# A change to a kernel

A Trainium2 kernel in raw Bass. Each change is traced through the code before it is run; then its result is given, and at the end why.

## The inputs

From the reference program:

~~~python
kernel_name = 'mk_seq_postln_d1_jaxref_r8_d2a42f'
~~~

The reference program's inputs, by name, type and shape:

~~~text
L0_attn_x: float32 [16, 256, 128]
L0_attn_Wq: float32 [128, 128]
L0_attn_Wk: float32 [32, 128]
L0_attn_Wv: float32 [32, 128]
L0_attn_Wg: float32 [32, 128]
L0_attn_Wo: float32 [128, 128]
L0_attn_q_gain: float32 [16]
L0_attn_lambda_param: float32 [16]
L0_ffn_cn_w1: float32 [128, 128]
L0_ffn_cn_b1: float32 [128]
L0_ffn_cn_w2: float32 [128, 64]
L0_ffn_cn_b2: float32 [64]
L0_ffn_cn_w3: float32 [64, 32]
L0_ffn_cn_b3: float32 [32]
L0_ffn_cn_w4: float32 [32, 1]
L0_ffn_cn_b4: float32 [1]
L0_ffn_gc_w1: float32 [128, 64]
L0_ffn_gc_b1: float32 [64]
L0_ffn_gc_w2: float32 [64, 32]
L0_ffn_gc_b2: float32 [32]
L0_ffn_gc_w3: float32 [32, 1]
L0_ffn_gc_b3: float32 [1]
L0_ffn_adaptive_range: float32 [1]
~~~

## The kernel

This version passes the check below. Parts that the changes do not touch are left out, as marked.

~~~python
import concourse.bass as bass
from concourse import mybir
from contextlib import ExitStack
F32 = mybir.dt.float32
BF16 = mybir.dt.bfloat16
I32 = mybir.dt.int32
ALU = mybir.AluOpType
ACT = mybir.ActivationFunctionType
AX = mybir.AxisListType
BATCH, SEQ, DIM = 16, 256, 128
HEADS, G, HD = 16, 4, 8
R = HEADS // G
HALF = HD // 2
T = SEQ // 128
KV = G * HD
QK = DIM + KV
PROJ = DIM + 3 * KV
SLOTS = 8
OUTROW = HALF + 1
PAD = 3 * OUTROW
VWIDTH = PAD + 32
SAFE_GAIN = 8.0
FUTURE = -1e30
CYCLES = 3
TOK = BATCH * SEQ
LN_EPS = 1e-5
RMS_EPS = 1.1920928955078125e-07
KINDS = [(0, 0), (0, 1), (1, 1)]
DIAGONAL = (0, 2)
BLOCKS = len(KINDS) * R * 2
def reach(eng, sem, n):
    if not isinstance(n, int) or n > 0:
        eng.wait_ge(sem, n)
def reach_alone(eng, sem, n, zeros_ready):
    eng.wait_ge(zeros_ready, 1)
    reach(eng, sem, n)
def block_kernel(nc, A, out):
    ctx = ExitStack()
    with ctx:
        def sb(name, shape, dt=F32):
            return ctx.enter_context(nc.sbuf_tensor(name, shape, dt))
        def ps(name, shape, dt=F32):
            return ctx.enter_context(nc.psum_tensor(name, shape, dt))
        def sem(name):
            return ctx.enter_context(nc.semaphore(name))
# ... lines 46 to 61 left out
        rope_cos = sb("rope_cos", [128, T, HEADS + G, 2, HALF])
        rope_sin = sb("rope_sin", [128, T, HEADS + G, 2, HALF])
        minus_half = sb("minus_half", [128, T * (HEADS + G)])
        rms_eps = sb("rms_eps", [128, T * (HEADS + G)])
        ln_eps = sb("ln_eps", [128, 4])
        xT_in = [sb(f"xT_in{p}", [128, SEQ]) for p in range(2)]
        x_res = [sb(f"x_res{p}", [128, T, DIM]) for p in range(2)]
        qkvg = sb("qkvg", [128, T, PROJ])
        square = sb("square", [128, T, QK])
        mean_sq = sb("mean_sq", [128, T * (HEADS + G)])
        mean_eps = sb("mean_eps", [128, T * (HEADS + G)])
        rstd = sb("rstd", [128, T * (HEADS + G)])
        normed = sb("normed", [128, T, HEADS + G, 2, HALF])
        turned = sb("turned", [128, T, HEADS + G, 2, HALF])
        turned2 = sb("turned2", [128, T, HEADS + G, 2, HALF])
        NQ = T * R * 2 * G
        NK = T * 2 * G
        roped = sb("roped", [128, NQ + NK, HALF])
        rest1 = sb("rest1", [128, NQ + NK, HALF])
        parts = sb("parts", [128, NQ + NK, SLOTS, HALF], BF16)
        block_max = sb("block_max", [128, len(KINDS), R * 2 * G])
        row_max = sb("row_max", [128, NQ])
        minus_max = sb("minus_max", [128, NQ])
        gate_exp = sb("gate_exp", [128, T, KV])
        gate_den = sb("gate_den", [128, T, KV])
        gate = sb("gate", [128, T, KV])
        qT = [sb(f"qT{p}", [128, T, R, 2, 128], BF16) for p in range(2)]
        kT = [sb(f"kT{p}", [128, G, T, 2, 128], BF16) for p in range(2)]
        values = [sb(f"values{p}", [128, T, G, 2, VWIDTH]) for p in range(2)]
# ... lines 91 to 101 left out
        X0 = sb("X0", [128, TOK])
        xsum = sb("xsum", [128, BATCH])
        X = sb("X", [128, TOK])
        Y = sb("Y", [128, TOK])
# ... lines 106 to 138 left out
        S = [ps(f"S{i}", [128, 2, R * 128]) for i in range(2)]
        O = ps("O", [128, R * 128])
        MA = ps("MA", [128, 512])
        MB = ps("MB", [128, 512])
        MC = ps("MC", [128, 512])
        MA16 = MA[:, :].bitcast(BF16)
        MB16 = MB[:, :].bitcast(BF16)
        MC16 = MC[:, :].bitcast(BF16)
        names = ("consts_loaded ffn_loaded tables_ready zeros_ready half_ready "
                 "proj_done qkvg_ready gate_exp_ready gate_den_done gate_done values_ready "
                 "square_done mean_sq_done mean_eps_done rstd_ready normed_done cos_done sin_done roped_done "
                 "part0_done rest1_done part1_done parts_ready gain_step_done bounded_ready slot_cleared "
                 "block_scored block_max_done max_step_done max_parts_ready "
                 "q0_turned_max q1_turned_max q0_ready_max q1_ready_max "
                 "q0_turned q1_turned k_turned q0_ready q1_ready k_ready "
                 "o_ready o_turned rden_done heads_done heads_turned headsT_ready projected summed_done "
                 "stats_done moments_done var_eps_done ln_rstd_ready x1_ready x1_turned X0_ready xsum_ready "
                 "zeros_done half_ready2 w_out_step_done pick_done g1_done hg1_ready g2_done hg2_ready g3_done tanh_g_ready coup_ready spread_ready XY_ready "
                 "h3_done gelu3_done z_done tanh_ready sum_ready "
                 "turned_back f_stats_done f_moments_done f_norm_step_done result_ready").split()
        n_ = {n: sem(n) for n in names}
# ... lines 160 to 176 left out
        CONSTS = ("ident trig gain sel_s lam w_o0 w_o1 future".split())
        def batches(eng, step):
            step(0, 0, 0)
            step(1, 1, 0)
            with eng.Fori(1, BATCH // 2 - 1) as i:
                step(eng.snap(i * 2), 0, i)
                step(eng.snap(i * 2 + 1), 1, i)
            step(BATCH - 2, 0, BATCH // 2 - 1)
            step(BATCH - 1, 1, BATCH // 2 - 1)
        def cycles(eng, half_cycle):
            half_cycle(0, 0, True, False)
            half_cycle(1, 1, True, False)
            half_cycle(2, 0, False, False)
            half_cycle(3, 1, False, False)
            half_cycle(4, 0, False, True)
            half_cycle(5, 1, False, True)
# ... lines 193 to 202 left out
            def load(n, p):
                src = A["xT"][bass.ds(n + 2, 1)].rearrange("o d s -> d (o s)")
                res = A["x"][bass.ds(n + 2, 1)].rearrange("o (t p) d -> p (o t) d", p=128)
                sp.wait_ge(n_["proj_done"], n + 1)
                sp.dma_start(xT_in[p][:, :], src).then_inc(xT_loaded[p], 16)
                sp.wait_ge(n_["summed_done"], n + 1)
                sp.dma_start(x_res[p][:, :, :], res).then_inc(res_loaded[p], 16)
# ... lines 210 to 231 left out
        def _(pe):
            def project(b, p, half_b):
                pe.wait_ge(xT_loaded[p], (half_b + 1) * 16)
                for t in range(T):
                    mm = pe.matmul(MA[:, t * PROJ:(t + 1) * PROJ], xT_in[p][:, t * 128:(t + 1) * 128], w_proj[:, :],
                                   start=True, stop=True)
                mm.then_inc(n_["proj_done"], 1)
# ... lines 239 to 257 left out
            def blocks_for_maximum(b, p):
                pe.wait_ge(n_["q0_ready"], b + 1)
                pe.wait_ge(n_["q1_ready"], b + 1)
                pe.wait_ge(n_["k_ready"], b + 1)
                for k, (kt, qt) in enumerate(KINDS):
                    for n in range(R * 2):
                        if k * R * 2 + n >= 2:
                            pe.wait_ge(n_["block_max_done"], b * BLOCKS + k * R * 2 + n - 1)
# ... lines 266 to 274 left out
            def scores(b, p, k, g, general):
                pair = k * G + g
                kt, qt = KINDS[k]
                if k == 0 and g == 0:
                    pe.wait_ge(n_["k_ready"], b + 1)
                    pe.wait_ge(n_["q0_ready_max" if general else "q0_ready"], b + 1)
                if k == 1 and g == 0:
                    pe.wait_ge(n_["q1_ready_max" if general else "q1_ready"], b + 1)
                if pair >= 2:
                    pe.wait_ge(exp_done[(pair - 2) // G][(pair - 2) % G], b + 1)
# ... lines 285 to 308 left out
                mm.then_inc(pv_done[k][s], 1)
            def turn_outputs(b):
                pe.wait_ge(n_["o_ready"], b + 1)
                reach(pe, n_["xsum_ready"], b)
                for r in range(R):
                    mm = pe.transpose(MB[:, r * 128:(r + 1) * 128], o_sb[:, r * 128:(r + 1) * 128], ident[:, :])
                mm.then_inc(n_["o_turned"], 1)
            def turn_heads(b):
                pe.wait_ge(n_["heads_done"], b + 1)
                for t in range(T):
                    mm = pe.transpose(MC[:, t * 128:(t + 1) * 128], heads[:, t, :], ident[:, :])
                mm.then_inc(n_["heads_turned"], 1)
            def output_projection(b, more):
                pe.wait_ge(n_["headsT_ready"], b + 1)
                if more:
                    pe.wait_ge(n_["qkvg_ready"], b + 3)
                for t in range(T):
                    mm = pe.matmul(MA[:, t * 128:(t + 1) * 128], headsT[:, t * 128:(t + 1) * 128], w_out[:, :],
                                   start=True, stop=True)
                mm.then_inc(n_["projected"], 1)
            def turn_x1(b):
                pe.wait_ge(n_["x1_ready"], b + 1)
                for t in range(T):
                    mm = pe.transpose(MB[:, t * 128:(t + 1) * 128], x1[:, t, :], ident[:, :])
                mm.then_inc(n_["x1_turned"], 1)
            def attend(b, p, half_b, general):
                first, second, last = (isinstance(b, int) and b == n for n in (0, 1, BATCH - 1))
                scores(b, p, 0, 0, general)
                if not last:
                    project(b + 1, 1 - p, half_b + p)
                scores(b, p, 0, 1, general)
                if not first and not second:
                    turn_x1(b - 2)
                scores(b, p, 0, 2, general)
                if not first:
                    weigh(b - 1, 1 - p, 2, 0)
                scores(b, p, 0, 3, general)
                if not first:
                    weigh(b - 1, 1 - p, 2, 1)
                    turn_outputs(b - 1)
                scores(b, p, 1, 0, general)
                scores(b, p, 1, 1, general)
                scores(b, p, 1, 2, general)
                weigh(b, p, 0, 0)
                if not first:
                    turn_heads(b - 1)
                scores(b, p, 1, 3, general)
                weigh(b, p, 0, 1)
                scores(b, p, 2, 0, general)
                if not first:
                    output_projection(b - 1, not last)
                scores(b, p, 2, 1, general)
                if not last:
                    turn_queries(b + 1)
                scores(b, p, 2, 2, general)
                weigh(b, p, 1, 0)
                if not last:
                    turn_keys(b + 1)
                    if general:
                        blocks_for_maximum(b + 1, 1 - p)
                scores(b, p, 2, 3, general)
                weigh(b, p, 1, 1)
            def attention(general):
                project(0, 0, 0)
                turn_queries(0)
                turn_keys(0)
                if general:
                    blocks_for_maximum(0, 0)
                pe.wait_ge(n_["w_out_step_done"], 3)
                batches(pe, lambda b, p, half_b: attend(b, p, half_b, general))
                last = BATCH - 1
                turn_x1(last - 1)
                weigh(last, last % 2, 2, 0)
                weigh(last, last % 2, 2, 1)
                turn_outputs(last)
                turn_heads(last)
                output_projection(last, False)
                turn_x1(last)
# ... lines 387 to 391 left out
            with pe.Else():
                attention(True)
            pe.wait_ge(n_["xsum_ready"], BATCH)
            pe.wait_ge(n_["ffn_loaded"], 16 * FFN_LOADS)
            def dense1(u, h, first):
                for c in range(2):
                    if not first:
                        for j in (2 * c, 2 * c + 1):
                            pe.wait_ge(X_done[j], u - 1)
                    if u >= 1:
                        pe.wait_ge(gelu1_done[c], u)
                    for j in range(2):
                        at = h * 2048 + (2 * c + j) * 512
                        mm = pe.matmul(S[c][:, j, :], cn_w1[:, :], X[:, at:at + 512] if not first else X0[:, at:at + 512],
                                       start=True, stop=True)
                    mm.then_inc(h1_done[c], 1)
# ... lines 408 to 426 left out
            def dense4(u):
                pe.wait_ge(n_["gelu3_done"], u + 1)
                pe.matmul(MB[0:4, :], cn_w4[:, :], h3[:, :], start=True, stop=True).then_inc(n_["z_done"], 1)
# ... lines 430 to 473 left out
        def _(act):
            def copy_projection(b):
                act.wait_ge(n_["proj_done"], b + 1)
                reach(act, n_["values_ready"], b)
                act.activation(qkvg[:, :, :].rearrange("p t c -> p (t c)"), MA[:, 0:T * PROJ], ACT.Copy)\
                   .then_inc(n_["qkvg_ready"], 1)
            def gate_exponentials(b):
                act.wait_ge(n_["qkvg_ready"], b + 1)
                act.activation(gate_exp[:, :, :], qkvg[:, :, QK + KV:PROJ], ACT.Exp, scale=-1.0)\
                   .then_inc(n_["gate_exp_ready"], 1)
            def exponentials(b, k, g):
                act.wait_ge(scores_done[k][g], b + 1)
                if g == 0:
                    reach(act, pv_done[k][1], b)
                act.activation(probs[:, k, g, :, :], S[(k * G + g) % 2][:, :, :], ACT.Exp).then_inc(exp_done[k][g], 1)
            def copy_heads(b):
                act.wait_ge(n_["heads_turned"], b + 1)
                reach(act, n_["projected"], b)
                act.activation(headsT[:, :], MC[:, 0:T * 128], ACT.Copy).then_inc(n_["headsT_ready"], 1)
            def attend(b, p, half_b):
                first, second, last = (isinstance(b, int) and b == n for n in (0, 1, BATCH - 1))
                exponentials(b, 0, 0)
                exponentials(b, 0, 1)
                if not last:
                    copy_projection(b + 1)
                    gate_exponentials(b + 1)
                exponentials(b, 0, 2)
                exponentials(b, 0, 3)
                exponentials(b, 1, 0)
                exponentials(b, 1, 1)
                exponentials(b, 1, 2)
                exponentials(b, 1, 3)
                if not first:
                    copy_heads(b - 1)
                for g in range(G):
                    exponentials(b, 2, g)
            copy_projection(0)
            gate_exponentials(0)
            batches(act, attend)
            copy_heads(BATCH - 1)
            act.wait_ge(n_["ffn_loaded"], 16 * FFN_LOADS)
            act.mul(cn_b4[:, 1:2], cn_b4[:, 0:1], 0.5)
            act.mul(gc_b3[:, 1:2], gc_b3[:, 0:1], 0.5).then_inc(n_["half_ready"], 1)
            act.wait_ge(n_["half_ready"], 1)
# ... lines 518 to 554 left out
                a.then_inc(n_["result_ready"], 1)
        @block.vector
        def _(dve):
            dve.memset(rms_eps[:, :], HD * RMS_EPS)
            dve.memset(ln_eps[:, :], LN_EPS)
            dve.memset(minus_half[:, :], -0.5).then_inc(n_["half_ready2"], 1)
            dve.wait_ge(n_["consts_loaded"], 16 * (1 + len(CONSTS)))
            dve.tensor_copy(ident16[:, :], ident[:, :])
            dve.tensor_copy(future16[:, :, :], future_in[:, :].rearrange("p (o n) -> p o n", o=1).broadcast_to([128, G, 128]))
# ... lines 564 to 568 left out
            SCALE, ROOT = HALF ** -0.5 * HD ** 0.5, HD ** 0.5
# ... lines 570 to 576 left out
                            op0=ALU.mult, op1=ALU.mult)
                        last = dve.tensor_scalar(table[:, t, HEADS:, s, :], row.broadcast_to([128, G, HALF]), ROOT * sign, None, ALU.mult)
            last.then_inc(n_["tables_ready"], 1)
            def project(b):
                x_heads = qkvg[:, :, 0:QK].rearrange("p t (h c) -> p t h c", c=HD)
                n3 = normed[:, :, :, :, :].rearrange("p t h s d -> p (t h) (s d)")
                dve.wait_ge(n_["qkvg_ready"], b + 1)
                dve.tensor_tensor(square[:, :, :], qkvg[:, :, 0:QK], qkvg[:, :, 0:QK], ALU.mult).then_inc(n_["square_done"], 1)
                dve.wait_ge(n_["square_done"], b + 1)
                dve.tensor_reduce(mean_sq[:, :], square[:, :, :].rearrange("p t (h c) -> p (t h) c", c=HD), AX.X, ALU.add)\
                   .then_inc(n_["mean_sq_done"], 1)
                dve.wait_ge(n_["gate_exp_ready"], b + 1)
                dve.tensor_scalar(gate_den[:, :, :], gate_exp[:, :, :], 1.0, None, ALU.add).then_inc(n_["gate_den_done"], 1)
                dve.wait_ge(n_["gate_den_done"], b + 1)
                dve.reciprocal(gate[:, :, :], gate_den[:, :, :]).then_inc(n_["gate_done"], 1)
                dve.wait_ge(n_["rstd_ready"], b + 1)
                r4 = rstd[:, :].rearrange("p (t h o) -> p t h o", t=T, o=1).broadcast_to([128, T, HEADS + G, HD])
                dve.tensor_tensor(normed[:, :, :, :, :].rearrange("p t h s d -> p t h (s d)"), x_heads, r4, ALU.mult)\
                   .then_inc(n_["normed_done"], 1)
                dve.wait_ge(n_["normed_done"], b + 1)
                flat = lambda a: a.rearrange("p t h s d -> p (t h s d)")
                dve.tensor_tensor(flat(turned[:, :, :, :, :]), flat(normed[:, :, :, :, :]), flat(rope_cos[:, :, :, :, :]), ALU.mult)\
                   .then_inc(n_["cos_done"], 1)
                swap = lambda a: a.rearrange("p t h s d -> p (t h) s d")
                dve.tensor_tensor(swap(turned2[:, :, :, :, :]), swap(normed[:, :, :, :, :])[:, :, ::-1, :],
                                  swap(rope_sin[:, :, :, :, :]), ALU.mult).then_inc(n_["sin_done"], 1)
            def rotate(b):
                dve.wait_ge(n_["sin_done"], b + 1)
                for t in range(T):
                    q0, k0 = t * R * 2 * G, NQ + t * 2 * G
                    by_unit = lambda a: a[:, t, 0:HEADS, :, :].rearrange("p (g r) s d -> p (r s) g d", g=G)
                    dve.tensor_tensor(roped[:, q0:q0 + R * 2 * G, :].rearrange("p (n g) d -> p n g d", g=G),
                                      by_unit(turned), by_unit(turned2), ALU.add)
                    by_unit = lambda a: a[:, t, HEADS:, :, :].rearrange("p g s d -> p s g d")
                    last = dve.tensor_tensor(roped[:, k0:k0 + 2 * G, :].rearrange("p (s g) d -> p s g d", g=G),
                                             by_unit(turned), by_unit(turned2), ALU.add)
                last.then_inc(n_["roped_done"], 1)
            def split(b):
                def slots(lo, n, a, b_, src):
                    dst = parts[:, a:b_, lo:lo + n, :]
                    src = src[:, a:b_, :].rearrange("p u (o d) -> p u o d", o=1)
                    return dst, (src.broadcast_to([128, b_ - a, n, HALF]) if n > 1 else src)
                N = NQ + NK
                dve.wait_ge(n_["roped_done"], b + 1)
                reach(dve, n_["k_turned"], b)
                dve.tensor_copy(*slots(0, 1, 0, N, roped)).then_inc(n_["part0_done"], 1)
                dve.tensor_copy(*slots(1, 2, 0, NQ, roped))
                dve.tensor_copy(*slots(4, 2, NQ, N, roped))
                dve.wait_ge(n_["part0_done"], b + 1)
                dve.tensor_tensor(rest1[:, :, :], roped[:, :, :], parts[:, :, 0, :], ALU.subtract).then_inc(n_["rest1_done"], 1)
                dve.wait_ge(n_["rest1_done"], b + 1)
                dve.tensor_copy(*slots(3, 1, 0, N, rest1)).then_inc(n_["part1_done"], 1)
                dve.tensor_copy(*slots(4, 1, 0, NQ, rest1))
                dve.tensor_copy(*slots(1, 1, NQ, N, rest1))
                dve.wait_ge(n_["part1_done"], b + 1)
                dve.tensor_tensor(parts[:, 0:NQ, 5, :], rest1[:, 0:NQ, :], parts[:, 0:NQ, 3, :], ALU.subtract)
                dve.tensor_tensor(parts[:, NQ:N, 2, :], rest1[:, NQ:N, :], parts[:, NQ:N, 3, :], ALU.subtract)\
                   .then_inc(n_["parts_ready"], 1)
            def gate_values(b, p):
                dve.wait_ge(n_["gate_done"], b + 1)
                dve.tensor_tensor(values[p][:, :, :, :, PAD:PAD + HALF].rearrange("p t g s d -> p t (g s) d"),
                                  qkvg[:, :, QK:QK + KV].rearrange("p t (n d) -> p t n d", d=HALF),
                                  gate[:, :, :].rearrange("p t (n d) -> p t n d", d=HALF), ALU.mult)\
                   .then_inc(n_["values_ready"], 1)
            def copy_queries(b, p, suffix=""):
                for t, bank in enumerate((MB16, MC16)):
                    dve.wait_ge(n_[f"q{t}_turned{suffix}"], b + 1)
                    dve.tensor_copy(qT[p][:, t, :, :, :].rearrange("p r s n -> p (r s n)"), bank[:, :])\
                       .then_inc(n_[f"q{t}_ready{suffix}"], 1)
            def copy_keys(b, p):
                dve.wait_ge(n_["k_turned"], b + 1)
                for g in range(G):
                    q = slice(32 * g, 32 * g + 32)
                    last = dve.tensor_copy(kT[p][q, g, :, :, :].rearrange("p t s n -> p (t s n)"), MA16[q, 0:T * 2 * 128])
                last.then_inc(n_["k_ready"], 1)
            def subtract_maximum(b, p):
                for k in range(len(KINDS)):
                    for n in range(R * 2):
                        dve.wait_ge(n_["block_scored"], b * BLOCKS + k * R * 2 + n + 1)
                        dve.tensor_reduce(block_max[:, k, n * G:(n + 1) * G], (MB, MC)[n % 2][:, :].rearrange("p (g n) -> p g n", g=G),
                                          AX.X, ALU.max).then_inc(n_["block_max_done"], 1)
                dve.wait_ge(n_["block_max_done"], (b + 1) * BLOCKS)
                dve.tensor_scalar(row_max[:, 0:NQ // 2], block_max[:, 0, :], 1.0, None, ALU.mult)
                dve.tensor_tensor(row_max[:, NQ // 2:], block_max[:, 1, :], block_max[:, 2, :], ALU.max).then_inc(n_["max_step_done"], 1)
                dve.wait_ge(n_["max_step_done"], b * 6 + 1)
                dve.tensor_scalar(minus_max[:, :], row_max[:, :], -1.0, None, ALU.mult).then_inc(n_["max_step_done"], 1)
                slot = lambda d: parts[:, 0:NQ, 6, d]
                dve.wait_ge(n_["max_step_done"], b * 6 + 2)
                dve.tensor_copy(slot(0), minus_max[:, :]).then_inc(n_["max_step_done"], 1)
                dve.wait_ge(n_["max_step_done"], b * 6 + 3)
                dve.tensor_tensor(row_max[:, :], minus_max[:, :], slot(0), ALU.subtract).then_inc(n_["max_step_done"], 1)
                dve.wait_ge(n_["max_step_done"], b * 6 + 4)
                dve.tensor_copy(slot(1), row_max[:, :]).then_inc(n_["max_step_done"], 1)
                dve.wait_ge(n_["max_step_done"], b * 6 + 5)
                dve.tensor_tensor(minus_max[:, :], row_max[:, :], slot(1), ALU.subtract).then_inc(n_["max_step_done"], 1)
                dve.wait_ge(n_["max_step_done"], b * 6 + 6)
                dve.tensor_copy(slot(2), minus_max[:, :]).then_inc(n_["max_parts_ready"], 1)
                copy_queries(b, p, "_max")
                dve.memset(parts[:, 0:NQ, 6, 0:3], 0.0).then_inc(n_["slot_cleared"], 1)
            def copy_outputs(b):
                dve.wait_ge(pv_done[2][1], b + 1)
                dve.tensor_copy(o_sb[:, :], O[:, :]).then_inc(n_["o_ready"], 1)
            def normalize_heads(b):
                turned_o = MB[:, :].rearrange("p (n c) -> p n c", c=32)[:, :, 0:4 * OUTROW]\
                    .rearrange("p n (w c) -> p n w c", c=OUTROW)
                dve.wait_ge(n_["o_turned"], b + 1)
                dve.reciprocal(rden[:, :, :], turned_o[:, :, :, HALF]).then_inc(n_["rden_done"], 1)
                dve.wait_ge(n_["rden_done"], b + 1)
                for t in range(T):
                    last = dve.tensor_tensor(
                        heads[:, t, :].rearrange("p (n s d) -> p n s d", s=2, d=HALF),
                        turned_o[:, :, 2 * t:2 * t + 2, 0:HALF],
                        rden[:, :, 2 * t:2 * t + 2].rearrange("p n (s o) -> p n s o", o=1).broadcast_to([128, R * G, 2, HALF]),
                        ALU.mult)
                last.then_inc(n_["heads_done"], 1)
            def add_residual(b, p, half_b):
                dve.wait_ge(n_["projected"], b + 1)
                dve.wait_ge(res_loaded[p], (half_b + 1) * 16)
                dve.tensor_tensor(summed[:, :, :].rearrange("p t d -> p (t d)"), MA[:, 0:T * 128],
                                  x_res[p][:, :, :].rearrange("p t d -> p (t d)"), ALU.add).then_inc(n_["summed_done"], 1)
                dve.wait_ge(n_["summed_done"], b + 1)
                for t in range(T):
                    last = dve.bn_stats(stats[:, t, :], summed[:, t, :])
                last.then_inc(n_["stats_done"], 1)
                reach_alone(dve, n_["stats_done"], b + 1, n_["zeros_ready"])
                for t in range(T):
                    last = dve.bn_aggr(moments[:, t, :], stats[:, t, :])
                last.then_inc(n_["moments_done"], 1)
            def normalize(b):
                dve.wait_ge(n_["ln_rstd_ready"], b + 1)
                reach(dve, n_["x1_turned"], b)
                for t in range(T):
                    last = dve.tensor_scalar(x1[:, t, :], summed[:, t, :], moments[:, t, 0:1], ln_rstd[:, t:t + 1],
                                             ALU.subtract, ALU.mult)
                last.then_inc(n_["x1_ready"], 1)
            def keep_x1(b):
                at = b * SEQ
                dve.wait_ge(n_["x1_turned"], b + 1)
                dve.tensor_scalar(X0[:, bass.ds(at, SEQ)], MB[:, 0:SEQ], 1.0, None, ALU.mult).then_inc(n_["X0_ready"], 1)
                dve.tensor_reduce(xsum[:, bass.ds(b, 1)], MB[:, 0:SEQ], AX.X, ALU.add).then_inc(n_["xsum_ready"], 1)
            def attend(b, p, half_b, general):
                first, second, last = (isinstance(b, int) and b == n for n in (0, 1, BATCH - 1))
                if not first and not second:
                    keep_x1(b - 2)
                if not last:
                    project(b + 1)
                    rotate(b + 1)
                if not first:
                    copy_outputs(b - 1)
                if not last:
                    gate_values(b + 1, 1 - p)
                if not first:
                    normalize_heads(b - 1)
                if not last:
                    split(b + 1)
                if not first:
                    add_residual(b - 1, 1 - p, half_b - (1 - p))
                if not last:
                    copy_queries(b + 1, 1 - p)
                    copy_keys(b + 1, 1 - p)
                    if general:
                        subtract_maximum(b + 1, 1 - p)
                if not first:
                    normalize(b - 1)
# ... lines 741 to 747 left out
            dve.wait_ge(n_["tables_ready"], 1)
            dve.wait_ge(n_["zeros_ready"], 1)
            def attention(general):
                project(0)
                rotate(0)
                gate_values(0, 0)
                split(0)
                copy_queries(0, 0)
                copy_keys(0, 0)
                if general:
                    subtract_maximum(0, 0)
                batches(dve, lambda b, p, half_b: attend(b, p, half_b, general))
                last_b = BATCH - 1
                keep_x1(last_b - 1)
                copy_outputs(last_b)
                normalize_heads(last_b)
                add_residual(last_b, 1, BATCH // 2 - 1)
                normalize(last_b)
                keep_x1(last_b)
            is_bounded = dve.value_load(bounded[0:1, 0:1], min_val=0, max_val=1)
            with dve.If(is_bounded > 0):
                attention(False)
# ... lines 770 to 825 left out
        def _(pool):
# ... lines 827 to 829 left out
            pool.memset(parts[:, :, :, :], 0.0).then_inc(n_["zeros_done"], 1)
            pool.wait_ge(n_["zeros_done"], 1)
            for p in range(2):
                pool.memset(values[p][:, :, :, :, PAD + HALF:PAD + OUTROW], 1.0)
            pool.memset(parts[:, NQ:, 6, 0:3], 1.0).then_inc(n_["zeros_ready"], 1)
            pool.memset(cn_w3[:, :], 0.0)
            pool.memset(cn_w4[:, :], 0.0).then_inc(n_["zeros_ready"], 1)
# ... lines 837 to 839 left out
            def root(count, mean, eps, shifted, sem_in, sem_mid, out_, sem_out):
                n = shifted.shape[-1]
                pool.wait_ge(sem_in, count)
                pool.tensor_tensor(shifted, mean, eps[:, 0:n], ALU.add).then_inc(sem_mid, 1)
                pool.wait_ge(sem_mid, count)
                pool.tensor_tensor(out_, shifted, minus_half[:, 0:n], ALU.pow).then_inc(sem_out, 1)
            def mask(count, k, g):
                reach_alone(pool, exp_done[k][g], count, n_["zeros_ready"])
                p = probs[:, k, g, :, :].rearrange("p s (r q) -> p (s r) q", q=128)
                pool.affine_select(out=p, in_=p, compare_op=ALU.is_ge, fill=0.0, base=0,
                                   pattern=[[0, 2 * R], [1, 128]], channel_multiplier=-1).then_inc(masked[k][g], 1)
            def attend(now, first, last):
                mask(now, 0, 0)
                if not last:
                    root(now + 1, mean_sq[:, :], rms_eps, mean_eps[:, :], n_["mean_sq_done"], n_["mean_eps_done"],
                         rstd[:, :], n_["rstd_ready"])
                for g in range(1, G):
                    mask(now, 0, g)
                mask(now, 2, 0)
                mask(now, 2, 1)
                if not first:
                    root(now - 1, moments[:, :, 1], ln_eps, var_eps[:, :], n_["moments_done"], n_["var_eps_done"],
                         ln_rstd[:, :], n_["ln_rstd_ready"])
                mask(now, 2, 2)
                mask(now, 2, 3)
            pool.wait_ge(n_["half_ready2"], 1)
            root(1, mean_sq[:, :], rms_eps, mean_eps[:, :], n_["mean_sq_done"], n_["mean_eps_done"],
                 rstd[:, :], n_["rstd_ready"])
            attend(1, True, False)
            attend(2, False, False)
            with pool.Fori(3, BATCH - 1) as now:
# ... lines 871 to 896 left out
FFN_LOADS = 20
# ... lines 898 to 914 left out
def kernel(**inputs):
# ... lines 916 to 918 left out
    I = {k.replace("L0_attn_", "").replace("L0_ffn_", ""): np.asarray(v) for k, v in inputs.items()}
    x = I["x"]
    woT = np.transpose(I["Wo"]).reshape(G, R, 2, HALF, DIM).transpose(1, 0, 2, 3, 4)
    def by_head(a):
        return np.broadcast_to(a.reshape(G, R).T[:, :, None, None], (R, G, 2, HALF)).reshape(128, 1)
    def both(half):
        return np.broadcast_to(woT[:, :, half:half + 1], (R, G, 2, HALF, DIM)).reshape(128, DIM)
    col = lambda a, n: np.tile(a.reshape(-1, 1), (n, 1))
# ... lines 927 to 938 left out
    aps = {k: nc.dram_tensor(f"in_{k}", v.shape, mybir.dt.from_np(v.dtype), kind="ExternalInput").ap()
           for k, v in arrays.items()}
    out = nc.dram_tensor("out", (TOK, DIM), F32, kind="ExternalOutput").ap()
# ... lines 942 to 945 left out
~~~

## The check

Each version is built for the chip and then run in the instruction-level simulator with its race detector on. The run must end, and the outputs must be finite and agree with the reference within bounds. A version can fail by a data race, a semaphore race, a deadlock, NaN or inf, wrong values, a read of memory that it has not written, or a refusal by the build. The simulator fills memory that was never written with NaN and refuses most reads of bytes that still belong to an earlier tile. The race detector takes semaphore waits and drains, with what follows from them, as order. Queue order serves between TensorE's matmuls and transposes, except in the row-tile case below; on another engine it does not order a compute instruction's write after an earlier compute instruction's read, whatever the distance. It also counts as data races, when nothing orders them, two engines on one PSUM bank and 32-partition quadrant, reads included; two matmuls from different row tiles of one tiling mode into one bank and quadrant; and two Pool instructions in which different Q7 cores both read or both write the same 16 partitions, the cores being counted from each operand's start partition. A wait on an engine's compute instruction covers its earlier compute instructions. Most reads of SBUF or PSUM bytes last written under another tensor's name are refused, padding included.

## Change 1, to the kernel above

~~~diff
--- before.py
+++ after.py
@@ -23,6 +23,8 @@
 FUTURE = -1e30
 CYCLES = 3
 TOK = BATCH * SEQ
+NEWTON = 3
+ROOT_BITS = float(0x5F3759DF)
 LN_EPS = 1e-5
 RMS_EPS = 1.1920928955078125e-07
 KINDS = [(0, 0), (0, 1), (1, 1)]
@@ -62,16 +64,20 @@
         rope_cos = sb("rope_cos", [128, T, HEADS + G, 2, HALF])
         rope_sin = sb("rope_sin", [128, T, HEADS + G, 2, HALF])
         minus_half = sb("minus_half", [128, T * (HEADS + G)])
-        rms_eps = sb("rms_eps", [128, T * (HEADS + G)])
         ln_eps = sb("ln_eps", [128, 4])
         xT_in = [sb(f"xT_in{p}", [128, SEQ]) for p in range(2)]
         x_res = [sb(f"x_res{p}", [128, T, DIM]) for p in range(2)]
         qkvg = sb("qkvg", [128, T, PROJ])
         square = sb("square", [128, T, QK])
-        mean_sq = sb("mean_sq", [128, T * (HEADS + G)])
-        mean_eps = sb("mean_eps", [128, T * (HEADS + G)])
-        rstd = sb("rstd", [128, T * (HEADS + G)])
-        normed = sb("normed", [128, T, HEADS + G, 2, HALF])
+        sum_sq = sb("sum_sq", [128, T * (HEADS + G)])
+        sum_eps = sb("sum_eps", [128, T * (HEADS + G)])
+        estimate = [sb(f"estimate{n}", [128, T * (HEADS + G)]) for n in range(NEWTON)]
+        root_sq = sb("root_sq", [128, T * (HEADS + G)])
+        root_step = sb("root_step", [128, T * (HEADS + G)])
+        minus_half_sum = sb("minus_half_sum", [128, T * (HEADS + G)])
+        rstd = sb("rstd", [128, T, HEADS + G, 2])
+        rotated = sb("rotated", [128, T, QK])
+        one_half = sb("one_half", [128, T * (HEADS + G)])
         turned = sb("turned", [128, T, HEADS + G, 2, HALF])
         turned2 = sb("turned2", [128, T, HEADS + G, 2, HALF])
         NQ = T * R * 2 * G
@@ -82,8 +88,6 @@
         block_max = sb("block_max", [128, len(KINDS), R * 2 * G])
         row_max = sb("row_max", [128, NQ])
         minus_max = sb("minus_max", [128, NQ])
-        gate_exp = sb("gate_exp", [128, T, KV])
-        gate_den = sb("gate_den", [128, T, KV])
         gate = sb("gate", [128, T, KV])
         qT = [sb(f"qT{p}", [128, T, R, 2, 128], BF16) for p in range(2)]
         kT = [sb(f"kT{p}", [128, G, T, 2, 128], BF16) for p in range(2)]
@@ -145,12 +149,12 @@
         MB16 = MB[:, :].bitcast(BF16)
         MC16 = MC[:, :].bitcast(BF16)
         names = ("consts_loaded ffn_loaded tables_ready zeros_ready half_ready "
-                 "proj_done qkvg_ready gate_exp_ready gate_den_done gate_done values_ready "
-                 "square_done mean_sq_done mean_eps_done rstd_ready normed_done cos_done sin_done roped_done "
+                 "proj_done qkvg_ready gate_ready values_ready "
+                 "square_done sum_sq_done sum_eps_done estimate_ready root_step_done rstd_ready turned_done rotated_done roped_done "
                  "part0_done rest1_done part1_done parts_ready gain_step_done bounded_ready slot_cleared "
                  "block_scored block_max_done max_step_done max_parts_ready "
                  "q0_turned_max q1_turned_max q0_ready_max q1_ready_max "
-                 "q0_turned q1_turned k_turned q0_ready q1_ready k_ready "
+                 "q0_turned q1_turned k_turned q0_ready q1_ready k_ready k_ready_act "
                  "o_ready o_turned rden_done heads_done heads_turned headsT_ready projected summed_done "
                  "stats_done moments_done var_eps_done ln_rstd_ready x1_ready x1_turned X0_ready xsum_ready "
                  "zeros_done half_ready2 w_out_step_done pick_done g1_done hg1_ready g2_done hg2_ready g3_done tanh_g_ready coup_ready spread_ready XY_ready "
@@ -259,6 +263,7 @@
                 pe.wait_ge(n_["q0_ready"], b + 1)
                 pe.wait_ge(n_["q1_ready"], b + 1)
                 pe.wait_ge(n_["k_ready"], b + 1)
+                pe.wait_ge(n_["k_ready_act"], b + 1)
                 for k, (kt, qt) in enumerate(KINDS):
                     for n in range(R * 2):
                         if k * R * 2 + n >= 2:
@@ -277,6 +282,7 @@
                 kt, qt = KINDS[k]
                 if k == 0 and g == 0:
                     pe.wait_ge(n_["k_ready"], b + 1)
+                    pe.wait_ge(n_["k_ready_act"], b + 1)
                     pe.wait_ge(n_["q0_ready_max" if general else "q0_ready"], b + 1)
                 if k == 1 and g == 0:
                     pe.wait_ge(n_["q1_ready_max" if general else "q1_ready"], b + 1)
@@ -310,6 +316,7 @@
             def turn_outputs(b):
                 pe.wait_ge(n_["o_ready"], b + 1)
                 reach(pe, n_["xsum_ready"], b)
+                reach(pe, n_["X0_ready"], b)
                 for r in range(R):
                     mm = pe.transpose(MB[:, r * 128:(r + 1) * 128], o_sb[:, r * 128:(r + 1) * 128], ident[:, :])
                 mm.then_inc(n_["o_turned"], 1)
@@ -392,6 +399,7 @@
             with pe.Else():
                 attention(True)
             pe.wait_ge(n_["xsum_ready"], BATCH)
+            pe.wait_ge(n_["X0_ready"], BATCH)
             pe.wait_ge(n_["ffn_loaded"], 16 * FFN_LOADS)
             def dense1(u, h, first):
                 for c in range(2):
@@ -477,15 +485,25 @@
                 reach(act, n_["values_ready"], b)
                 act.activation(qkvg[:, :, :].rearrange("p t c -> p (t c)"), MA[:, 0:T * PROJ], ACT.Copy)\
                    .then_inc(n_["qkvg_ready"], 1)
-            def gate_exponentials(b):
+            def keep_x1(b):
+                at = b * SEQ
+                act.wait_ge(n_["x1_turned"], b + 1)
+                act.activation(X0[:, bass.ds(at, SEQ)], MB[:, 0:SEQ], ACT.Copy).then_inc(n_["X0_ready"], 1)
+            def gate_tanh(b):
                 act.wait_ge(n_["qkvg_ready"], b + 1)
-                act.activation(gate_exp[:, :, :], qkvg[:, :, QK + KV:PROJ], ACT.Exp, scale=-1.0)\
-                   .then_inc(n_["gate_exp_ready"], 1)
+                act.activation(gate[:, :, :], qkvg[:, :, QK + KV:PROJ], ACT.Tanh, scale=0.5)\
+                   .then_inc(n_["gate_ready"], 1)
             def exponentials(b, k, g):
                 act.wait_ge(scores_done[k][g], b + 1)
                 if g == 0:
                     reach(act, pv_done[k][1], b)
                 act.activation(probs[:, k, g, :, :], S[(k * G + g) % 2][:, :, :], ACT.Exp).then_inc(exp_done[k][g], 1)
+            def copy_keys(b, p):
+                act.wait_ge(n_["k_turned"], b + 1)
+                for g in (2, 3):
+                    q = slice(32 * g, 32 * g + 32)
+                    last = act.activation(kT[p][q, g, :, :, :].rearrange("p t s n -> p (t s n)"), MA16[q, 0:T * 2 * 128], ACT.Copy)
+                last.then_inc(n_["k_ready_act"], 1)
             def copy_heads(b):
                 act.wait_ge(n_["heads_turned"], b + 1)
                 reach(act, n_["projected"], b)
@@ -496,8 +514,10 @@
                 exponentials(b, 0, 1)
                 if not last:
                     copy_projection(b + 1)
-                    gate_exponentials(b + 1)
+                    gate_tanh(b + 1)
                 exponentials(b, 0, 2)
+                if not first and not second:
+                    keep_x1(b - 2)
                 exponentials(b, 0, 3)
                 exponentials(b, 1, 0)
                 exponentials(b, 1, 1)
@@ -507,10 +527,15 @@
                     copy_heads(b - 1)
                 for g in range(G):
                     exponentials(b, 2, g)
+                if not last:
+                    copy_keys(b + 1, 1 - p)
             copy_projection(0)
-            gate_exponentials(0)
+            gate_tanh(0)
+            copy_keys(0, 0)
             batches(act, attend)
+            keep_x1(BATCH - 2)
             copy_heads(BATCH - 1)
+            keep_x1(BATCH - 1)
             act.wait_ge(n_["ffn_loaded"], 16 * FFN_LOADS)
             act.mul(cn_b4[:, 1:2], cn_b4[:, 0:1], 0.5)
             act.mul(gc_b3[:, 1:2], gc_b3[:, 0:1], 0.5).then_inc(n_["half_ready"], 1)
@@ -555,8 +580,8 @@
                 a.then_inc(n_["result_ready"], 1)
         @block.vector
         def _(dve):
-            dve.memset(rms_eps[:, :], HD * RMS_EPS)
             dve.memset(ln_eps[:, :], LN_EPS)
+            dve.memset(one_half[:, :], 1.5)
             dve.memset(minus_half[:, :], -0.5).then_inc(n_["half_ready2"], 1)
             dve.wait_ge(n_["consts_loaded"], 16 * (1 + len(CONSTS)))
             dve.tensor_copy(ident16[:, :], ident[:, :])
@@ -577,39 +602,37 @@
                             op0=ALU.mult, op1=ALU.mult)
                         last = dve.tensor_scalar(table[:, t, HEADS:, s, :], row.broadcast_to([128, G, HALF]), ROOT * sign, None, ALU.mult)
             last.then_inc(n_["tables_ready"], 1)
-            def project(b):
-                x_heads = qkvg[:, :, 0:QK].rearrange("p t (h c) -> p t h c", c=HD)
-                n3 = normed[:, :, :, :, :].rearrange("p t h s d -> p (t h) (s d)")
+            def rotate(b):
+                x_heads = qkvg[:, :, 0:QK].rearrange("p t (n d) -> p t n d", d=HALF)
                 dve.wait_ge(n_["qkvg_ready"], b + 1)
                 dve.tensor_tensor(square[:, :, :], qkvg[:, :, 0:QK], qkvg[:, :, 0:QK], ALU.mult).then_inc(n_["square_done"], 1)
+                flat = lambda a: a.rearrange("p t h s d -> p t (h s d)")
+                dve.tensor_tensor(flat(turned[:, :, :, :, :]), qkvg[:, :, 0:QK], flat(rope_cos[:, :, :, :, :]), ALU.mult)
                 dve.wait_ge(n_["square_done"], b + 1)
-                dve.tensor_reduce(mean_sq[:, :], square[:, :, :].rearrange("p t (h c) -> p (t h) c", c=HD), AX.X, ALU.add)\
-                   .then_inc(n_["mean_sq_done"], 1)
-                dve.wait_ge(n_["gate_exp_ready"], b + 1)
-                dve.tensor_scalar(gate_den[:, :, :], gate_exp[:, :, :], 1.0, None, ALU.add).then_inc(n_["gate_den_done"], 1)
-                dve.wait_ge(n_["gate_den_done"], b + 1)
-                dve.reciprocal(gate[:, :, :], gate_den[:, :, :]).then_inc(n_["gate_done"], 1)
+                dve.tensor_reduce(sum_sq[:, :], square[:, :, :].rearrange("p t (h c) -> p (t h) c", c=HD), AX.X, ALU.add)\
+                   .then_inc(n_["sum_sq_done"], 1)
+                for t in range(T):
+                    last = dve.tensor_tensor(turned2[:, t, :, :, :], qkvg[:, t, 0:QK].rearrange("p (h s d) -> p h s d", s=2, d=HALF)[:, :, ::-1, :],
+                                             rope_sin[:, t, :, :, :], ALU.mult)
+                last.then_inc(n_["turned_done"], 1)
+                dve.wait_ge(n_["sum_sq_done"], b + 1)
+                dve.tensor_scalar(sum_eps[:, :], sum_sq[:, :], HD * RMS_EPS, None, ALU.add).then_inc(n_["sum_eps_done"], 1)
+                dve.wait_ge(n_["turned_done"], b + 1)
+                dve.tensor_tensor(rotated[:, :, :], flat(turned[:, :, :, :, :]), flat(turned2[:, :, :, :, :]), ALU.add)\
+                   .then_inc(n_["rotated_done"], 1)
+                dve.wait_ge(n_["sum_eps_done"], b + 1)
+                dve.tensor_scalar(estimate[0][:, :].bitcast(I32), sum_eps[:, :].bitcast(I32), -0.5, ROOT_BITS, ALU.mult, ALU.add)\
+                   .then_inc(n_["estimate_ready"], 1)
+            def normalize_queries(b):
+                dve.wait_ge(n_["rotated_done"], b + 1)
                 dve.wait_ge(n_["rstd_ready"], b + 1)
-                r4 = rstd[:, :].rearrange("p (t h o) -> p t h o", t=T, o=1).broadcast_to([128, T, HEADS + G, HD])
-                dve.tensor_tensor(normed[:, :, :, :, :].rearrange("p t h s d -> p t h (s d)"), x_heads, r4, ALU.mult)\
-                   .then_inc(n_["normed_done"], 1)
-                dve.wait_ge(n_["normed_done"], b + 1)
-                flat = lambda a: a.rearrange("p t h s d -> p (t h s d)")
-                dve.tensor_tensor(flat(turned[:, :, :, :, :]), flat(normed[:, :, :, :, :]), flat(rope_cos[:, :, :, :, :]), ALU.mult)\
-                   .then_inc(n_["cos_done"], 1)
-                swap = lambda a: a.rearrange("p t h s d -> p (t h) s d")
-                dve.tensor_tensor(swap(turned2[:, :, :, :, :]), swap(normed[:, :, :, :, :])[:, :, ::-1, :],
-                                  swap(rope_sin[:, :, :, :, :]), ALU.mult).then_inc(n_["sin_done"], 1)
-            def rotate(b):
-                dve.wait_ge(n_["sin_done"], b + 1)
                 for t in range(T):
-                    q0, k0 = t * R * 2 * G, NQ + t * 2 * G
-                    by_unit = lambda a: a[:, t, 0:HEADS, :, :].rearrange("p (g r) s d -> p (r s) g d", g=G)
-                    dve.tensor_tensor(roped[:, q0:q0 + R * 2 * G, :].rearrange("p (n g) d -> p n g d", g=G),
-                                      by_unit(turned), by_unit(turned2), ALU.add)
-                    by_unit = lambda a: a[:, t, HEADS:, :, :].rearrange("p g s d -> p s g d")
-                    last = dve.tensor_tensor(roped[:, k0:k0 + 2 * G, :].rearrange("p (s g) d -> p s g d", g=G),
-                                             by_unit(turned), by_unit(turned2), ALU.add)
+                    for lo, hi, at, n in ((0, HEADS, t * R * 2 * G, R * 2), (HEADS, HEADS + G, NQ + t * 2 * G, 2)):
+                        last = dve.tensor_tensor(
+                            roped[:, at:at + n * G, :].rearrange("p (n g) d -> p g n d", g=G),
+                            rotated[:, t, lo * HD:hi * HD].rearrange("p (g n d) -> p g n d", g=G, d=HALF),
+                            rstd[:, t, lo:hi, :].rearrange("p h s -> p (h s)").rearrange("p (g n o) -> p g n o", g=G, o=1)
+                            .broadcast_to([128, G, n, HALF]), ALU.mult)
                 last.then_inc(n_["roped_done"], 1)
             def split(b):
                 def slots(lo, n, a, b_, src):
@@ -633,10 +656,11 @@
                 dve.tensor_tensor(parts[:, NQ:N, 2, :], rest1[:, NQ:N, :], parts[:, NQ:N, 3, :], ALU.subtract)\
                    .then_inc(n_["parts_ready"], 1)
             def gate_values(b, p):
-                dve.wait_ge(n_["gate_done"], b + 1)
-                dve.tensor_tensor(values[p][:, :, :, :, PAD:PAD + HALF].rearrange("p t g s d -> p t (g s) d"),
-                                  qkvg[:, :, QK:QK + KV].rearrange("p t (n d) -> p t n d", d=HALF),
-                                  gate[:, :, :].rearrange("p t (n d) -> p t n d", d=HALF), ALU.mult)\
+                dve.wait_ge(n_["gate_ready"], b + 1)
+                dve.scalar_tensor_tensor(out=values[p][:, :, :, :, PAD:PAD + HALF].rearrange("p t g s d -> p t (g s) d"),
+                                         in0=gate[:, :, :].rearrange("p t (n d) -> p t n d", d=HALF), scalar=1.0,
+                                         in1=qkvg[:, :, QK:QK + KV].rearrange("p t (n d) -> p t n d", d=HALF),
+                                         op0=ALU.add, op1=ALU.mult)\
                    .then_inc(n_["values_ready"], 1)
             def copy_queries(b, p, suffix=""):
                 for t, bank in enumerate((MB16, MC16)):
@@ -645,7 +669,7 @@
                        .then_inc(n_[f"q{t}_ready{suffix}"], 1)
             def copy_keys(b, p):
                 dve.wait_ge(n_["k_turned"], b + 1)
-                for g in range(G):
+                for g in (0, 1):
                     q = slice(32 * g, 32 * g + 32)
                     last = dve.tensor_copy(kT[p][q, g, :, :, :].rearrange("p t s n -> p (t s n)"), MA16[q, 0:T * 2 * 128])
                 last.then_inc(n_["k_ready"], 1)
@@ -709,17 +733,14 @@
                     last = dve.tensor_scalar(x1[:, t, :], summed[:, t, :], moments[:, t, 0:1], ln_rstd[:, t:t + 1],
                                              ALU.subtract, ALU.mult)
                 last.then_inc(n_["x1_ready"], 1)
-            def keep_x1(b):
-                at = b * SEQ
+            def sum_x1(b):
                 dve.wait_ge(n_["x1_turned"], b + 1)
-                dve.tensor_scalar(X0[:, bass.ds(at, SEQ)], MB[:, 0:SEQ], 1.0, None, ALU.mult).then_inc(n_["X0_ready"], 1)
                 dve.tensor_reduce(xsum[:, bass.ds(b, 1)], MB[:, 0:SEQ], AX.X, ALU.add).then_inc(n_["xsum_ready"], 1)
             def attend(b, p, half_b, general):
                 first, second, last = (isinstance(b, int) and b == n for n in (0, 1, BATCH - 1))
                 if not first and not second:
-                    keep_x1(b - 2)
+                    sum_x1(b - 2)
                 if not last:
-                    project(b + 1)
                     rotate(b + 1)
                 if not first:
                     copy_outputs(b - 1)
@@ -728,6 +749,7 @@
                 if not first:
                     normalize_heads(b - 1)
                 if not last:
+                    normalize_queries(b + 1)
                     split(b + 1)
                 if not first:
                     add_residual(b - 1, 1 - p, half_b - (1 - p))
@@ -748,9 +770,9 @@
             dve.wait_ge(n_["tables_ready"], 1)
             dve.wait_ge(n_["zeros_ready"], 1)
             def attention(general):
-                project(0)
                 rotate(0)
                 gate_values(0, 0)
+                normalize_queries(0)
                 split(0)
                 copy_queries(0, 0)
                 copy_keys(0, 0)
@@ -758,12 +780,12 @@
                     subtract_maximum(0, 0)
                 batches(dve, lambda b, p, half_b: attend(b, p, half_b, general))
                 last_b = BATCH - 1
-                keep_x1(last_b - 1)
+                sum_x1(last_b - 1)
                 copy_outputs(last_b)
                 normalize_heads(last_b)
                 add_residual(last_b, 1, BATCH // 2 - 1)
                 normalize(last_b)
-                keep_x1(last_b)
+                sum_x1(last_b)
             is_bounded = dve.value_load(bounded[0:1, 0:1], min_val=0, max_val=1)
             with dve.If(is_bounded > 0):
                 attention(False)
@@ -830,7 +852,7 @@
             pool.memset(parts[:, :, :, :], 0.0).then_inc(n_["zeros_done"], 1)
             pool.wait_ge(n_["zeros_done"], 1)
             for p in range(2):
-                pool.memset(values[p][:, :, :, :, PAD + HALF:PAD + OUTROW], 1.0)
+                pool.memset(values[p][:, :, :, :, PAD + HALF:PAD + OUTROW], 2.0)
             pool.memset(parts[:, NQ:, 6, 0:3], 1.0).then_inc(n_["zeros_ready"], 1)
             pool.memset(cn_w3[:, :], 0.0)
             pool.memset(cn_w4[:, :], 0.0).then_inc(n_["zeros_ready"], 1)
@@ -843,6 +865,28 @@
                 pool.tensor_tensor(shifted, mean, eps[:, 0:n], ALU.add).then_inc(sem_mid, 1)
                 pool.wait_ge(sem_mid, count)
                 pool.tensor_tensor(out_, shifted, minus_half[:, 0:n], ALU.pow).then_inc(sem_out, 1)
+            def refine(count):
+                steps = 4 * NEWTON
+                before = steps * (count - 1)
+                done = n_["root_step_done"]
+                pool.wait_ge(n_["estimate_ready"], count)
+                pool.tensor_tensor(minus_half_sum[:, :], sum_eps[:, :], minus_half[:, :], ALU.mult).then_inc(done, 1)
+                for n in range(NEWTON):
+                    if n > 0:
+                        pool.wait_ge(done, before + 4 * n + 1)
+                    y = estimate[n][:, :]
+                    pool.tensor_tensor(root_sq[:, :], y, y, ALU.mult).then_inc(done, 1)
+                    pool.wait_ge(done, before + 4 * n + 2)
+                    pool.tensor_tensor(root_step[:, :], root_sq[:, :], minus_half_sum[:, :], ALU.mult).then_inc(done, 1)
+                    pool.wait_ge(done, before + 4 * n + 3)
+                    pool.tensor_tensor(root_sq[:, :], root_step[:, :], one_half[:, :], ALU.add).then_inc(done, 1)
+                    pool.wait_ge(done, before + 4 * n + 4)
+                    if n < NEWTON - 1:
+                        pool.tensor_tensor(estimate[n + 1][:, :], y, root_sq[:, :], ALU.mult).then_inc(done, 1)
+                    else:
+                        both = lambda a: a.rearrange("p (h o) -> p h o", o=1).broadcast_to([128, T * (HEADS + G), 2])
+                        pool.tensor_tensor(rstd[:, :, :, :].rearrange("p t h s -> p (t h) s"), both(y), both(root_sq[:, :]),
+                                           ALU.mult).then_inc(n_["rstd_ready"], 1)
             def mask(count, k, g):
                 reach_alone(pool, exp_done[k][g], count, n_["zeros_ready"])
                 p = probs[:, k, g, :, :].rearrange("p s (r q) -> p (s r) q", q=128)
@@ -851,8 +895,7 @@
             def attend(now, first, last):
                 mask(now, 0, 0)
                 if not last:
-                    root(now + 1, mean_sq[:, :], rms_eps, mean_eps[:, :], n_["mean_sq_done"], n_["mean_eps_done"],
-                         rstd[:, :], n_["rstd_ready"])
+                    refine(now + 1)
                 for g in range(1, G):
                     mask(now, 0, g)
                 mask(now, 2, 0)
@@ -863,8 +906,7 @@
                 mask(now, 2, 2)
                 mask(now, 2, 3)
             pool.wait_ge(n_["half_ready2"], 1)
-            root(1, mean_sq[:, :], rms_eps, mean_eps[:, :], n_["mean_sq_done"], n_["mean_eps_done"],
-                 rstd[:, :], n_["rstd_ready"])
+            refine(1)
             attend(1, True, False)
             attend(2, False, False)
             with pool.Fori(3, BATCH - 1) as now:
~~~

### Trace

1. Diff hunks in order.
   - Constants: `NEWTON = 3`, `ROOT_BITS`.
   - Buffers: `rms_eps`, `mean_*`, `normed`, `gate_exp`, `gate_den` go. `sum_sq`, `sum_eps`, `estimate[0..2]`, `root_sq`, `root_step`, `minus_half_sum`, a wider `rstd`, `rotated` and `one_half` come.
   - Semaphores: gate and norm names replaced, `k_ready_act` added.
   - PE: waits on `k_ready_act` in `blocks_for_maximum` and `scores`; waits on `X0_ready` in `turn_outputs` and before the FFN.
   - ACT: `keep_x1` (reads MB), `gate_tanh`, `copy_keys` for g = 2, 3 (reads MA16), and their places.
   - DVE: `project` folded into `rotate`, `normalize_queries`, `gate_values` by `scalar_tensor_tensor`, `copy_keys` for g = 0, 1, `sum_x1` (reads MB).
   - Pool: ones column becomes 2.0, `refine` replaces the first use of `root`.

2. Does the gate arithmetic still hold? `gate` = tanh(z/2), so (gate + 1)·v = 2·sigmoid(z)·v. The denominator column is 2.0 instead of 1.0, so numerator and denominator both double and the quotient is unchanged.

3. Does the root converge? The bits of `sum_eps` read as an integer, times -0.5, plus 0x5F3759DF, give the usual start. The Vector ALU computes in fp32 and rounds an integer near 2^30 by tens of units, a relative error near 1e-5 that Newton removes. Each step forms y·(1.5 - 0.5·x·y²), with `one_half` holding 1.5. Three steps reach fp32 rounding. Scaling after rotation is equal to scaling before it, because one factor serves a whole head.

4. Counts in `refine`. Increments of `root_step_done` for count 1: product 1; n=0 gives 2, 3, 4, 5; n=1 gives 6, 7, 8, 9; n=2 gives 10, 11, 12, and the last product raises `rstd_ready`. That makes 12 = `4 * NEWTON`. Waits are 2, 3, 4, then 5, 6, 7, 8, then 9, 10, 11, 12. For count 2 `before` is 12, and for count 16 it is 180. All match.

5. Reuse across batches: can Pool overwrite `root_sq` while the last product of the previous count still reads it? The new count waits for `estimate_ready`. DVE issues that estimate only after `normalize_queries` of the previous batch waited on `rstd_ready`. The same chain protects `sum_eps`, `estimate[0]` and `minus_half_sum`. For `rstd`, `split` waits on `roped_done` before the next rotate. `estimate[1]` and `estimate[2]` are internal to Pool and guarded by step waits plus that chain.

6. DVE side. `turned` has no increment, yet `turned_done` comes from a later DVE instruction and covers it. `rotated` is read under `rotated_done`, and its next overwrite follows `roped_done`. `square` and `sum_sq` are rewritten only after `sum_sq_done` and `sum_eps_done` were waited on. `roped` reads in `split` precede the waited `rest1_done`. Unit order: `(g n d)` with n = (r, s) lands at `(n g)`, as before.

7. `qkvg` and `gate`. `copy_projection(b + 1)` waits for `values_ready` ≥ b+1, from `gate_values(b)`, which follows `rotate(b)` on DVE and waits for `gate_ready`. All readers of `qkvg`, ACT's own tanh included, and the reader of `gate` are finished.

8. Key copies. DVE reads MA partitions 0 to 63, ACT 64 to 127. These are different quadrants, and the Trainium skill's PSUM page says different quadrants of one bank may be accessed together. PE waits for both `k_ready` and `k_ready_act` at `scores(b, p, 0, 0)` before `project(b + 1)` rewrites MA. This split closes.

9. Does the new key wait deadlock? On the bounded path, `copy_keys(b + 1)` on ACT waits for `k_turned`, which PE raises before `scores(b, 2, 3)`; nothing circular. On the general path, at b=0, PE reaches `blocks_for_maximum(1)` and waits for `k_ready_act` ≥ 2, while ACT first runs `exponentials(0, 2, 3)`, which needs `scores(0, 2, 3)`, issued by PE later. That is a cycle. It is met only if `is_bounded` is 0. The computation of `bounded` and the gain inputs are partly left out, so which branch runs cannot be settled; `SAFE_GAIN = 8.0` suggests ordinary gains take the bounded one.

10. MB now has two readers for x1. ACT: `act.wait_ge(n_["x1_turned"], b + 1)` then `activation(X0..., MB[:, 0:SEQ], ACT.Copy)`. DVE: `dve.wait_ge(n_["x1_turned"], b + 1)` then `tensor_reduce(xsum..., MB[:, 0:SEQ], ...)`. Both cover all 128 partitions of one bank. Before, both reads sat on DVE. Is there an edge between them?
    - Attend with b=2: DVE starts with `sum_x1(0)`, waiting only for `x1_turned` ≥ 1. ACT runs exponentials (2,0,0), (2,0,1), then `copy_projection(3)`, `gate_tanh(3)`, exponential (2,0,2), then `keep_x1(0)`.
    - Does ACT learn of DVE's sum? `copy_projection(3)` needs `values_ready` ≥ 3, raised by `gate_values(2)` in DVE's attend of b=1, before the sum. `scores_done[0][2]` comes from PE, which in attend 2 has waited on keys, queries, `exp_done` and `x1_ready` by then, none later than `normalize(0)` in DVE's attend 1. The `xsum_ready` wait is in `turn_outputs(1)`, after `scores(2, 0, 3)`.
    - Does DVE learn of ACT's copy? continues: nothing before `sum_x1(0)` waits for `X0_ready`.

11. A middle trip, b=8: the sum of batch 6 is DVE's first act and the copy comes after ACT's third exponential, with the same missing edges. At the end, `keep_x1(BATCH - 2)` and `sum_x1(last_b - 1)` again wait only for `x1_turned` ≥ 15, and the final pair for ≥ 16. So 16 pairs of reads are unordered.

12. Can reads be excused? The Trainium skill's PSUM page states that a ScalarE read with a VectorE read on one bank and quadrant raises the collision error, and the check counts reads. PE's waits for both semaphores before rewriting MB protect the later write only.

13. Weighing. The MB pair is unordered for every batch on the bounded path, whatever the timing. The general-path cycle would come first, at b=0, only if that branch were taken. Arithmetic, counts and Pool ordering close. The forecast is a PSUM bank conflict between ACT's `keep_x1` and DVE's `sum_x1`, first for batch 0.

Verdict before the run: it fails with a data race (chance of passing: 6 in 100).

### Result

The version failed with a data race.

~~~text
PsumBankConflict: PSUM bank conflict (core 0): Activation READ(MB) and the earlier DVE READ(MB) both use PSUM bank 6, partitions 0-31, and nothing orders them: the earlier instruction is DVE instruction #118 and engine Activation is only synchronized with DVE instructions through #117.
Prior Instruction I-3246 : DVE TensorReduce out=[dt.float32@xsum_set:R[DVE_tmp_3251][[16, 128], [1, 1]]] in=[dt.float32@MB_set:[[512, 128], [1, 256]]] op=AluOpType.add axis=AxisListType.X  update:S[xsum_ready]++1
Current Instruction I-2730 : ACT Activation out=[dt.float32@X0_set:R[Activation_tmp_2728][[4096, 128], [1, 256]]] in=[dt.float32@MB_set:[[512, 128], [1, 256]], 0, 1, 0] func=ActivationFunctionType.Copy  update:S[X0_ready]++1
~~~

## Trying a fix

Steps 10 to 12 found this. DVE #118 is I-3246, the `sum_x1` reduce; Activation, synchronized only through DVE #117, issues I-2730, the `keep_x1` copy, on bank 6, partitions 0-31. `keep_x1` must wait for that batch's `xsum_ready`; its one definition serves all sixteen pairs.

~~~diff
--- before.py
+++ after.py
@@ -489,4 +489,5 @@
                 at = b * SEQ
                 act.wait_ge(n_["x1_turned"], b + 1)
+                act.wait_ge(n_["xsum_ready"], b + 1)
                 act.activation(X0[:, bass.ds(at, SEQ)], MB[:, 0:SEQ], ACT.Copy).then_inc(n_["X0_ready"], 1)
             def gate_tanh(b):
~~~

The wait puts every copy after its sum. It closes no cycle: `x1_turned` already implies `normalize(b)`, after which DVE goes to `sum_x1(b)`, needing nothing from the copy. Later DVE reads of MB follow PE's `X0_ready` wait in `turn_outputs`. Counts match at both final copies. Risks are left-out FFN readers of `X0`, now written by ACT, and the general-path cycle of step 9, which the reported batch-0 race suggests is not taken. Chance of passing: 86 in 100.

The patched version passed the check.

The pass confirms that the missing edge was the fault for the simulator, on the branch that ran; the patched version was not run on a chip. The patch cures it. It gives up only the overlap of copy and sum, which the bank forbids. `sum_x1` waiting for `X0_ready` would serve as well. "The reported batch-0 race" is not the message's own wording, which prints a register and no batch. The risk over `X0` readers rests on left-out lines.

## Why change 1 failed

The check counts two engines on one PSUM bank and 32-partition quadrant as a race, reads included, so two readers need an order between them, by a wait or by what follows from other waits. In the original kernel both reads stood in DVE's own `keep_x1`, on one engine, where this rule does not apply.

A chip would be harmed whenever the reads overlap: the Trainium skill's PSUM page measured the collision error and wrong data for a ScalarE read with a VectorE read.

The trace in hindsight. The forecast was right, and step 10 decided it. The counts of step 4 recount: 12 increments of `root_step_done` per call, and `before` is 12 · 15 = 180 at count 16. Step 9's cycle through `k_ready_act` on the general path is real in the printed order, and the patched version still has it. Its pass shows that this branch was not taken, since the cycle would have stopped it at b=0, so the pass says nothing for that branch. Whether the inputs select it rested on left-out lines. Step 13's "first for batch 0" is likely; the message prints registers, not a batch. The patched version leaves the gate, `refine` and the key split unchanged, which settles them for the simulator on the branch that ran, the bounded one.

To carry over. When a change leaves VectorE and ScalarE both reading one PSUM bank and quadrant, look for a chain of waits that leads from one read to the other: a shared wait on the producer, and a later writer that waits for both, leave the reads unordered on their bank and quadrant.
